# A change to a kernel

A Trainium2 kernel in raw Bass. Each change is traced through the code before it is run; then its result is given, and at the end why.

## The inputs

From the reference program:

~~~python
kernel_name = 'mk_conv_preact_d2_conv_nchw128_r2_3a5c0e'
~~~

The reference program's inputs, by name, type and shape:

~~~text
x: float32 [8, 64, 80, 80]
L0_conv_w_off: float32 [18, 64, 3, 3]
L0_conv_b_off: float32 [18]
L0_conv_w_conv: float32 [64, 64, 3, 3]
L0_conv_b_conv: float32 [64]
L1_conv_gamma: float32 [64]
L1_conv_beta: float32 [64]
L1_conv_w1: float32 [128, 64]
L1_conv_b1: float32 [128]
L1_conv_w2: float32 [64, 128]
L1_conv_b2: float32 [64]
~~~

## The kernel

This version passes the check below. Parts that the changes do not touch are left out, as marked.

~~~python
import itertools
from contextlib import ExitStack
import numpy as np
import concourse.bass as bass
from concourse import mybir
F32 = mybir.dt.float32
BF16 = mybir.dt.bfloat16
F16 = mybir.dt.float16
I32 = mybir.dt.int32
ALU = mybir.AluOpType
ACT = mybir.ActivationFunctionType
AX = mybir.AxisListType
N_IMG, C, H, W = 8, 64, 80, 80
PAIRS = N_IMG // 2
PX = H * W
P = 2 * C
TAPS = 9
GEN = 9
HID = 2 * C
HP, WP = H + 2, W + 2
BAND = 8
BANDS = H // BAND
BPX = BAND * W
TILES = BPX // 128
NT = BANDS * TILES
ROWS = 4
CPX = ROWS * W
CHUNKS = H // ROWS
# ... lines 29 to 34 stand in the diff
LN_SHIFT = 2.0 ** 30
# ... lines 36 to 43 stand in the diff
def constants():
    c = np.zeros((P, N_CONST), np.float32)
    def put(name, a):
        c[:a.shape[0], _COLS[name][0]:_COLS[name][1]] = a
# ... lines 48 to 50 left out
    row = np.arange(2 * OFFC)
    sel = np.zeros((P, 4))
# ... lines 53 to 57 left out
    blk = np.zeros((P, 32))
# ... lines 59 to 61 left out
    for name, part in (("hash_hi", code // 256 * 256), ("hash_lo", code % 256)):
        m = np.zeros((P, 32))
        m[k, k // C] = np.tile(part, 2)
        put(name, m)
# ... lines 66 to 79 stand in the diff
        self.eng, self.sem, self.base, self.n = eng, sem, 0, 0
    def link(self, ins):
        ins.then_inc(self.sem, 1)
        self.n += 1
        self.eng.wait_ge(self.sem, self.base + self.n)
# ... lines 85 to 87 left out
        self.per = per
    def end(self, iterations):
# ... lines 90 to 96 stand in the diff
        def sem(name):
            return ctx.enter_context(nc.semaphore(name))
        cst = sb("cst", [P, N_CONST])
        def const(name, rows=P):
            a, b = _COLS[name]
            return cst[0:rows, a:b]
# ... lines 103 to 110 left out
        vec = sb("vec", [P, 8])
        b_conv, gamma, beta, b1, b2 = (vec[:, k:k + 1] for k in range(5))
# ... lines 113 to 119 stand in the diff
        zbuf = sb("zbuf", [P, HP * WP])
        gat = sb("gat", [P, 2, TILES, 2, 2 * ENTRY])
# ... lines 122 to 127 left out
        hsum = sb("hsum", [P, 2, BAND * (W // 2)])
# ... lines 129 to 132 left out
        enh = sb("enh", [P, PX])
        at = 0
# ... lines 135 to 144 left out
        stats = sb("stats", [P, CHUNKS * 6])
        stats_a = sb("stats_a", [P, 16 * 6])
        sv = sb("sv", [P, 24])
        sa = sb("sa", [P, 24])
        pos = sb("pos", [P, NT * 2, 2])
        cell = sb("cell", [P, NT * 2, 2])
        tent = sb("tent", [P, 2, NT * 2, 2])
        ent = sb("ent", [P, NT * 2])
# ... lines 153 to 178 stand in the diff
        setup_dve = sem("setup_dve"); setup_pe = sem("setup_pe"); ready = sem("ready"); pool_zero = sem("pool_zero"); table_zero = sem("table_zero")
        x_in = [sem(f"x_in{k}") for k in range(2)]
        dve = sem("dve"); act_own = sem("act_own")
        grp_in = sem("grp_in"); grp_out = sem("grp_out"); ln_in = sem("ln_in"); ln_out = sem("ln_out")
        norm_a = sem("norm_a"); norm_b = sem("norm_b")
        g_ok = sem("g_ok"); z_ps = sem("z_ps"); z_sb = sem("z_sb"); t_ps = sem("t_ps"); tok_ok = sem("tok_ok")
        tok_out = [sem(f"tok_out{k}") for k in range(2)]
        z_shift = sem("z_shift"); off_ps = sem("off_ps"); idx_ok = sem("idx_ok")
        staged = [sem(f"staged{k}") for k in range(2)]
        gat_in = [sem(f"gat_in{k}") for k in range(2)]
        corners_ok = sem("corners_ok"); high_ok = sem("high_ok"); wtok_ok = sem("wtok_ok"); biased = sem("biased"); w_ps = sem("w_ps"); w_sb = sem("w_sb"); w_end = sem("w_end")
# ... lines 190 to 200 stand in the diff
        def sweep(eng, step, own=None, links=0):
            step(0, 0, 0, 0)
# ... lines 203 to 210 left out
        def rows(buf, first, n=BAND, width=W, col=0, wide=W):
            return buf[:, bass.ds(first * wide, n * wide)].rearrange("p (r w) -> p r w", w=wide)[:, :, col:col + width]
# ... lines 213 to 220 stand in the diff
                sp.dma_start(conv_raw[half * C:(half + 1) * C, :],
                             w_conv_d.rearrange("o c a b -> o (c a b)")).then_inc(w_in, 16)
                sp.dma_start(w1_raw[:, half, :], w1_d).then_inc(w_in, 16)
# ... lines 224 to 231 left out
            for q in range(PAIRS):
                for im in range(2):
                    a = im * IMG_ENTRIES
                    sp.dma_start(tables[q][a:a + W, 0:C], zbuf[0:W, 0:C]).then_inc(table_zero, 16)
                    sp.dma_start(tables[q][a + PX:a + PX + W, C:2 * C], zbuf[0:W, 0:C]).then_inc(table_zero, 16)
            for q in ROUNDS:
                cur, last, nxt = 0 <= q < PAIRS, q >= 1, q + 1 < PAIRS
                if last:
                    with sp.Fori(0, BANDS // 2) as i:
                        for u in range(2):
                            at = (i * 2 + u) * BPX
# ... lines 243 to 249 stand in the diff
                with sp.Fori(0, BANDS // 2) as i:
                    for u in range(2):
                        if nxt:
                            sp.wait_ge(tok_ok, AHEAD + BANDS * (q + 1) + i * 2 + u + 1)
# ... lines 254 to 263 left out
                if nxt:
                    sp.wait_ge(z_sb, AHEAD + CHUNKS * (q + 2))
                    for t in range(TAPS):
                        dy, dx = t // 3, t % 3
                        src = zbuf[t:2 * OFFC:TAPS, :].rearrange("p (h w) -> p h w", w=WP)[:, dy:dy + H, dx:dx + W]
                        sp.dma_start(zbuf[64 + t:64 + 2 * OFFC:TAPS, 0:PX].rearrange("p (h w) -> p h w", w=W), src)\
                          .then_inc(z_shift, 16)
                if cur:
                    for u in range(2):
                        sp.wait_ge(m_out[u], AHEAD + 16 * 3 * (BANDS // 2) * (q + 1))
# ... lines 274 to 279 stand in the diff
            for counter in (biased, z_ps, t_ps, wtok_ok, z_sb, tok_ok, w_sb, w_ps, x1_ok, m_ps, m_sb, feat_ok, h_sb, f_ps, y_ok, r_done, conv_ps, *tok_out, *m_out):
                pool.sem_inc(counter, AHEAD)
# ... lines 282 to 291 stand in the diff
                    pool.wait_ge(tok_out[k], AHEAD + 16 * 4 * (BANDS // 2) * (q + 1))
                before = (BANDS // 2) * q
# ... lines 294 to 307 left out
        def _(act):
# ... lines 309 to 316 left out
            for q in ROUNDS:
                cur, last, nxt = 0 <= q < PAIRS, q >= 1, q + 1 < PAIRS
                x = xb[q % 2]
                def relu(b, k):
# ... lines 321 to 324 left out
                    for im in range(2):
                        ins = nc.scalar.activation(hid[:, im, :], ps[:, 4 + im, 0:CPX], ACT.Relu, bias=b1)
                    ins.then_inc(h_sb, 1)
                def step(b, n, u, behind):
                    if last:
                        relu(b, 0)
                    if cur:
                        act.wait_ge(corners_ok, BANDS * q + b + 1)
                        act.wait_ge(w_ps, AHEAD + BANDS * q + b - 1)
                        act.wait_ge(c_in, 16)
# ... lines 335 to 341 stand in the diff
                    if cur:
# ... lines 343 to 350 left out
                        for im in range(2):
                            ins = nc.scalar.activation(wring[:, u, im, 1:1 + BAND, 1:1 + W], image[:, im], ACT.Copy)
# ... lines 353 to 376 left out
                with act.Fori(0, BANDS // 2) as i:
                    for u in range(2):
                        at = (i * 2 + u) * BPX
                        band = BANDS * q + i * 2 + u
                        band_a = BANDS * (q + 1) + i * 2 + u
                        if nxt:
# ... lines 383 to 392 stand in the diff
                            nc.scalar.activation(d_band[:, u, :], d_band[:, u, :], ACT.Abs)
                            nc.scalar.activation(s_band[:, u, :], src, ACT.Sign, bias=sv[:, 8:9], scale=sv[:, 7:8])
                            nc.scalar.activation(q_band[:, u, :], src, ACT.Square, bias=sv[:, 8:9], scale=sv[:, 7:8]).then_inc(feat_ok, 1)
# ... lines 396 to 402 left out
                        if cur:
                            nc.scalar.activation(enh[:, bass.ds(at, BPX)], src, ACT.Identity,
                                                 bias=sv[:, 16:17], scale=sv[:, 15:16]).then_inc(enh_ok, 1)
                            act.wait_ge(m_out[u], AHEAD + 16 * 3 * ((BANDS // 2) * q + i))
                            for k in range(2):
                                act.wait_ge(m_ps, AHEAD + 2 * band + k + 1)
                                act.wait_ge(c_in, 16)
                                nc.scalar.activation(m_band[:, u, k * CPX:(k + 1) * CPX], ps[0:96, 2 + k, 0:CPX],
                                                     ACT.Copy).then_inc(m_sb, 1)
# ... lines 412 to 427 stand in the diff
                    nc.scalar.activation(rn[:, 2], rn[:, 1], ACT.Exp, scale=-0.5).then_inc(r_act, 1)
                    act.wait_ge(r_dve, (before + i) * 5 + 4)
                    nc.scalar.activation(sel[:, 0], sim[:, :, :], ACT.Exp).then_inc(r_act, 1)
        @block.vector
        def _(v):
            own = Chain(v, dve)
            def link(ins):
                own.link(ins)
# ... lines 436 to 449 left out
            for o in range(2):
                link(nc.vector.tensor_scalar(sv[:, 22 + o:23 + o], sv[:, 20 + o:21 + o], 1.0 / TAPS, None, ALU.mult))
                link(nc.vector.tensor_scalar(grid_b[:, :, o], const("grid").rearrange("p (t o) -> p t o", o=2)[:, :, o],
                                             sv[:, 22 + o:23 + o], None, ALU.add))
# ... lines 454 to 459 stand in the diff
            link(nc.vector.scalar_tensor_tensor(out=conv_scale[:, 0:1], in0=conv_scale[:, 1:2], scalar=-1.0, in1=conv_scale[:, 0:1],
# ... lines 461 to 464 left out
            for a in range(2):
                ins = nc.vector.tensor_scalar(dup[:, :, a, :], conv_raw[0:C, :].rearrange("p (c t) -> p t c", t=TAPS),
# ... lines 467 to 495 left out
            for q in ROUNDS:
                cur, last, nxt = 0 <= q < PAIRS, q >= 1, q + 1 < PAIRS
                x, other = xb[q % 2], xb[(q + 1) % 2]
# ... lines 499 to 505 stand in the diff
                def output(b, k):
                    chunk = b * 2 + k
                    v.wait_ge(f_ps, AHEAD + CHUNKS * (q - 1) + chunk + 1)
# ... lines 509 to 520 stand in the diff
                                                 hs[:, :, 0, :], hs[:, :, 1, :], ALU.add))
# ... lines 522 to 551 left out
                if cur:
# ... lines 553 to 558 left out
                    nc.vector.tensor_copy(sv[:, 18:20], sv[:, 0:2]).then_inc(grp_in, 1)
                    link(nc.vector.tensor_copy(xd[:, 1:41, 0:42:41], xd[:, 1:41, 1:41:39]))
                    link(nc.vector.tensor_copy(xd[:, 0:42:41, :], xd[:, 1:41:39, :]))
                if nxt:
# ... lines 563 to 569 stand in the diff
                    link(nc.vector.bn_aggr(sa[:, 0:2], stats_a[:, :]))
# ... lines 571 to 591 left out
                    nc.vector.tensor_scalar(blk_r[:, :], const("blk"), sv[:, 7:8], None, ALU.mult).then_inc(norm_b, 1)
                    v.wait_ge(wtok_ok, AHEAD + BANDS * (q + 1))
                with v.Fori(0, BANDS // 2) as i:
                    if cur:
                        own.loop(i, 8)
                    for u in range(2):
                        band = BANDS * q + i * 2 + u
                        if cur:
# ... lines 600 to 607 left out
                            for a in range(2):
# ... lines 609 to 615 stand in the diff
                            v.wait_ge(tok_out[u], AHEAD + 16 * 4 * ((BANDS // 2) * (q + 1) + i))
                            nc.vector.tensor_copy(tok[:, u].rearrange("p t i c -> p (t i c)"),
                                                  flat[:, 6 * u * 512:6 * u * 512 + BPX]).then_inc(tok_ok, 1)
# ... lines 619 to 655 left out
                nc.vector.tensor_scalar(diag[:, 0:4], const("ident", 4)[:, 0:4], diag[:, 4:5], None, ALU.mult).then_inc(sm_dve, 1)
# ... lines 657 to 667 left out
                link(nc.vector.tensor_scalar(kmap[:], kmap[:], MAGIC, MAGIC, ALU.add, ALU.subtract))
# ... lines 669 to 707 stand in the diff
                    def rlink(ins):
                        k_own[0] += 1
                        ins.then_inc(r_own, 1)
# ... lines 711 to 730 stand in the diff
                    for _ in range(2):
                        rlink(nc.vector.tensor_tensor(rn[:, 3], rn[:, 2], rn[:, 2], ALU.mult))
                        rlink(nc.vector.tensor_tensor(rn[:, 3], rn[:, 3], rn[:, 0], ALU.mult))
                        rlink(nc.vector.tensor_scalar(rn[:, 3], rn[:, 3], -0.5, 1.5, ALU.mult, ALU.add))
# ... lines 735 to 776 stand in the diff
                pe.wait_ge(grp_in, n + 1)
                nc.tensor.matmul(ps[:, bank, 0:2], const("group"), t[:, 18:20], start=True, stop=True).then_inc(grp_out, 1)
            pe.wait_ge(c_in, 16)
            ident = const("ident")
            pe.wait_ge(ready, 1)
            for t in range(TAPS):
                ins = nc.tensor.transpose(ps[:, t // 8, (t % 8) * C:(t % 8 + 1) * C], conv_dup[:, t * P:(t + 1) * P],
# ... lines 784 to 787 left out
            nc.tensor.transpose(ps[:, 2, 0:C], w2_raw[:, :], const("ident", C)[:, 0:C]).then_inc(setup_pe, 1)
            pe.wait_ge(ready, 2)
            for q in ROUNDS:
# ... lines 791 to 877 left out
                if nxt:
                    pe.wait_ge(tok_ok, AHEAD + BANDS * (q + 2))
                    pe.wait_ge(z_shift, 16 * TAPS * (q + 2))
                    for n in range(NT):
                        ins = nc.tensor.matmul(ps[:, 6, 4 * n:4 * n + 4], zbuf[64:64 + 2 * OFFC, n * P:(n + 1) * P],
                                               cst[64:64 + 2 * OFFC, _COLS["selz"][0]:_COLS["selz"][1]], start=True, stop=True)
                    ins.then_inc(off_ps, 1)
                if not cur:
                    continue
                pe.wait_ge(sm_dve, 5 * q + 1)
                nc.tensor.transpose(ps[0:4, 7, 0:H], mm[:, 0:4], const("ident", H)[:, 0:H]).then_inc(sm_pe, 1)
# ... lines 889 to 923 stand in the diff
        "L1_conv_w1", "L1_conv_b1", "L1_conv_w2", "L1_conv_b2"]
def kernel(**inputs):
# ... lines 926 to 928 left out
    arrays, args = {}, []
    for name in _INS:
# ... lines 931 to 934 left out
        args.append(nc.dram_tensor(name, a.shape, F32, kind="ExternalInput").ap())
    arrays["consts"] = constants()
# ... lines 937 to 942 stand in the diff
    return r.results[0]["y"].reshape(N_IMG, C, H, W)
~~~

## The check

Each version is built for the chip and then run in the instruction-level simulator with its race detector on. The run must end, and the outputs must be finite and agree with the reference within bounds. A version can fail by a data race, a semaphore race, a deadlock, NaN or inf, wrong values, a read of memory that it has not written, or a refusal by the build. The simulator fills memory that was never written with NaN and refuses most reads of bytes that still belong to an earlier tile.

## Change 1, to the kernel above

~~~diff
--- before.py
+++ after.py
@@ -29,6 +29,11 @@
 EPS = 1e-5
 ENTRY = 2 * C
 IMG_ENTRIES = W + PX
+X0 = W + 1
+SEG = 16
+SPR = W // SEG
+SLOTS = P // SEG
+NSEG = H * SPR + SLOTS
 AHEAD = 64
 MAGIC = 12582912.0
 OFFC = 2 * TAPS
@@ -36,8 +41,8 @@
 _COLS = {}
 _n = 0
 for _name, _w in [("ident", P), ("group", P), ("selz", 4), ("grid", NT * 2), ("blk", 32), ("hash_hi", 32),
-                  ("hash_lo", 32), ("tri", H), ("pair", H), ("iota", H), ("hval", 1), ("one", 1),
-                  ("lower", GEN * GEN), ("rowmask", HP)]:
+                  ("hash_lo", 32), ("tri", H), ("pair", H), ("iota", NSEG), ("place", 1 + SPR), ("one", 1),
+                  ("lower", GEN * GEN), ("frame", HP)]:
     _COLS[_name] = (_n, _n + _w)
     _n += _w
 N_CONST = _n
@@ -66,14 +71,14 @@
     h = np.arange(H)
     put("tri", (h[:, None] < h[None, :]) * 1.0)
     put("pair", (h[:, None] == h[None, :]) * 1.0 + (h[:, None] + 1 == h[None, :]))
-    put("iota", np.tile(h, (P, 1)))
-    put("hval", h[:, None])
+    put("iota", np.tile(np.arange(NSEG), (P, 1)))
+    put("place", np.concatenate([h[:, None], np.tile(np.arange(SPR), (H, 1))], 1))
     put("one", np.ones((P, 1)))
     j = np.arange(GEN)
     put("lower", np.tile((j[None, :] < j[:, None]).reshape(1, -1) * 1.0, (P, 1)))
     m = np.ones((P, HP))
     m[:, [0, -1]] = 0.0
-    put("rowmask", m)
+    put("frame", m)
     return c
 class Chain:
     def __init__(self, eng, sem):
@@ -90,7 +95,7 @@
         assert self.n == self.per, (self.n, self.per)
         self.base, self.n = self.saved
         self.n += iterations * self.per
-def program(nc, x_d, w_off_d, b_off_d, w_conv_d, b_conv_d, gamma_d, beta_d, w1_d, b1_d, w2_d, b2_d, const_d, tables, sums, out_d):
+def program(nc, x_d, w_off_d, b_off_d, w_conv_d, b_conv_d, gamma_d, beta_d, w1_d, b1_d, w2_d, b2_d, const_d, tables, sums, kmap_d, out_d):
     with ExitStack() as ctx:
         def sb(name, shape, dt=F32):
             return ctx.enter_context(nc.sbuf_tensor(name, shape, dt))
@@ -113,7 +118,7 @@
         grid_b = sb("grid_b", [P, NT, 2])
         hash_lhs = sb("hash_lhs", [P, 2, 32], BF16)
         blk_bf = sb("blk_bf", [P, 32], BF16)
-        xb = [sb(f"xb{k}", [P, HP * W]) for k in range(2)]
+        xb = [sb(f"xb{k}", [P, X0 + PX + 2 * W]) for k in range(2)]
         g_band = sb("g_band", [P, 2, BPX])
         d_band = sb("d_band", [P, 2, BPX])
         m_band = sb("m_band", [96, 2, BPX])
@@ -153,26 +158,33 @@
         maps = sb("maps", [H, 4, 2, W])
         fl = sb("fl", [H, 2, 2, W])
         kmap = sb("kmap", [H, 2, W])
-        kcol = sb("kcol", [H, 2, H])
+        counts_b = sb("counts_b", [P, 2])
+        seg = sb("seg", [H, 5, SPR])
+        segi = sb("segi", [H, 2, 2, SPR])
+        place = sb("place", [H, 1 + SPR], BF16)
         mm = sb("mm", [H, 12])
         diag = sb("diag", [4, 8])
         ones4 = sb("ones4", [4, H])
-        hot = sb("hot", [H, H + 1])
-        lst = sb("lst", [1, H + 2], I32)
+        hot = sb("hot", [H, SPR, NSEG], BF16)
+        lst = sb("lst", [1, 2, NSEG], I32)
+        runs = sb("runs", [1, 2], I32)
         cum = sb("cum", [1, 2])
         blk_r = sb("blk_r", [P, 32])
-        grow = sb("grow", [P, 3, WP])
-        gsq = d_band[:].rearrange("p u n -> p (u n)")[:, GEN * W:GEN * W + 3 * WP].rearrange("p (a w) -> p a w", a=3)
-        prod = d_band[:].rearrange("p u n -> p (u n)")[:, 0:GEN * W].rearrange("p (j w) -> p j w", w=W)
-        rn = sb("rn", [H, 6, GEN, 2])
-        sim = sb("sim", [H, 2, GEN])
-        cmp = sb("cmp", [H, 2, 2, GEN, GEN])
-        sel = sb("sel", [H, 6, 2, GEN])
-        dent = sb("dent", [H, 2, 2])
-        wrep = m_band[0:H].rearrange("p u n -> p (u n)")[:, 0:GEN * P].rearrange("p (j i c) -> p j i c", j=GEN, i=2)
-        agg = hsum[:, 1, 0:2 * W].rearrange("p (a w) -> p a w", a=2)
+        patch = sb("patch", [P, SLOTS, 3, SEG + 2])
+        prod = d_band[:].rearrange("p u n -> p (u n)")[:, 0:GEN * P].rearrange("p (j w) -> p j w", w=P)
+        rn = sb("rn", [P, 6, GEN, 2])
+        sim = sb("sim", [P, 2, GEN])
+        cmp = sb("cmp", [P, 2, 2, GEN, GEN])
+        sel = sb("sel", [P, 6, 2, GEN])
+        dent = sb("dent", [P, 2, 2])
+        wrep = sb("wrep", [P, GEN, 2, C])
+        gsq = wrep[:].rearrange("p j i c -> p j (i c)")
+        agg = sb("agg", [P, 2, P])
         def windows(dy):
-            return bass.AP(grow[:].tensor, grow[:, dy, 0:1].offset, [list(grow[:].ap[0]), [1, 3], [1, W]])
+            return bass.AP(patch[:].tensor, patch[:, 0, dy, 0:1].offset,
+                           [list(patch[:].ap[0]), [1, 3], [3 * (SEG + 2), SLOTS], [1, SEG]])
+        def split_pixels(t):
+            return t.rearrange("p j (s w) -> p j s w", s=SLOTS)
         ps = ctx.enter_context(nc.psum_tensor("ps", [P, 8, 512], F32))
         flat = ps[:, :, :].rearrange("p b n -> p (b n)")
         c_in = sem("c_in"); w_in = sem("w_in")
@@ -190,11 +202,11 @@
         conv_ps = sem("conv_ps"); x1_ok = sem("x1_ok")
         d_ok = sem("d_ok"); feat_ok = sem("feat_ok"); m_ps = sem("m_ps"); m_sb = sem("m_sb"); enh_ok = sem("enh_ok")
         maps_in = sem("maps_in")
-        sm_pe = sem("sm_pe"); sm_dve = sem("sm_dve"); lst_ok = sem("lst_ok")
+        sm_pe = sem("sm_pe"); sm_dve = sem("sm_dve"); lst_ok = sem("lst_ok"); kmap_ok = sem("kmap_ok"); kmap_out = sem("kmap_out"); counts_in = sem("counts_in")
         r_act = sem("r_act"); r_dve = sem("r_dve"); r_pe = sem("r_pe"); r_own = sem("r_own"); r_done = sem("r_done")
         ln_r = sem("ln_r")
         h_ps = sem("h_ps"); h_sb = sem("h_sb"); f_ps = sem("f_ps"); y_ok = sem("y_ok")
-        y_out = sem("y_out"); r_done2 = sem("r_done2")
+        y_out = sem("y_out"); r_done2 = sem("r_done2"); r_rows = sem("r_rows")
         m_out = [sem(f"m_out{k}") for k in range(2)]
         block = ctx.enter_context(nc.Block())
         ROUNDS = range(-1, PAIRS + 1)
@@ -213,8 +225,8 @@
         @block.sync
         def _(sp):
             sp.dma_start(cst[:, :], const_d).then_inc(c_in, 16)
-            sp.dma_start(xb[0][:, W:W + PX], x_d[0]).then_inc(x_in[0], 16)
-            sp.dma_start(xb[1][:, W:W + PX], x_d[1]).then_inc(x_in[1], 16)
+            sp.dma_start(xb[0][:, X0:X0 + PX], x_d[0]).then_inc(x_in[0], 16)
+            sp.dma_start(xb[1][:, X0:X0 + PX], x_d[1]).then_inc(x_in[1], 16)
             for half in range(2):
                 sp.dma_start(w_off_raw[half * C:(half + 1) * C, :].rearrange("c (o t) -> c o t", t=TAPS),
                              w_off_d.rearrange("o c a b -> c o (a b)")).then_inc(w_in, 16)
@@ -243,7 +255,7 @@
                             sp.wait_ge(y_ok, AHEAD + CHUNKS * (q - 1) + (i * 2 + u) * 2 + 2)
                             sp.dma_start(out_d[q - 1][:, bass.ds(at, BPX)], enh[:, bass.ds(at, BPX)]).then_inc(y_out, 16)
                             if nxt:
-                                sp.dma_start(xb[(q + 1) % 2][:, bass.ds(at + W, BPX)], x_d[q + 1][:, bass.ds(at, BPX)])\
+                                sp.dma_start(xb[(q + 1) % 2][:, bass.ds(at + X0, BPX)], x_d[q + 1][:, bass.ds(at, BPX)])\
                                   .then_inc(x_in[(q + 1) % 2], 16)
                 if q == PAIRS:
                     continue
@@ -274,6 +286,20 @@
                     for k, (kind, shift) in enumerate(((0, 0), (1, 0), (2, 0), (1, 1))):
                         sp.dma_start(maps[0:H - shift, k], sums[kind][:, shift * W:PX].rearrange("i (h w) -> h i w", w=W))\
                           .then_inc(maps_in, 16)
+                    sp.wait_ge(kmap_ok, q + 1)
+                    sp.dma_start(kmap_d.rearrange("i (h w) -> h i w", w=W), kmap[:, :, :]).then_inc(kmap_out, 16)
+                    sp.wait_ge(lst_ok, q + 1)
+                    runs_here = sp.value_load(runs[0:1, 0:1], min_val=1, max_val=NSEG // SLOTS)
+                    before = sp.value_load(runs[0:1, 1:2], min_val=0, max_val=NSEG // SLOTS * PAIRS)
+                    sp.wait_ge(kmap_out, 16 * (q + 1))
+                    with sp.Fori(0, runs_here) as i:
+                        for slot in range(SLOTS):
+                            h = sp.value_load(lst[0:1, 0, bass.ds(i * SLOTS + slot, 1)], min_val=0, max_val=H - 1)
+                            g = sp.value_load(lst[0:1, 1, bass.ds(i * SLOTS + slot, 1)], min_val=0, max_val=SPR - 1)
+                            if slot == 0:
+                                sp.wait_ge(r_done, AHEAD + before + i)
+                            sp.dma_start(counts_b[slot * SEG:(slot + 1) * SEG, :],
+                                         kmap_d[:, bass.ds(h * W + g * SEG, SEG)].rearrange("i n -> n i")).then_inc(counts_in, 16)
             sp.wait_ge(y_out, 16 * BANDS * PAIRS)
         @block.gpsimd
         def _(pool):
@@ -282,10 +308,10 @@
             nc.gpsimd.memset(zbuf[:, :], 0.0).then_inc(pool_zero, 1)
             nc.gpsimd.memset(wring[:], 0.0).then_inc(pool_zero, 1)
             nc.gpsimd.memset(zeros[:, :], 0.0).then_inc(pool_zero, 1)
-            nc.gpsimd.memset(grow[:, :, :], 0.0).then_inc(pool_zero, 1)
+            nc.gpsimd.memset(patch[:], 0.0).then_inc(pool_zero, 1)
             for k in range(2):
-                nc.gpsimd.memset(xb[k][:, 0:W], 0.0).then_inc(pool_zero, 1)
-                nc.gpsimd.memset(xb[k][:, W + PX:], 0.0).then_inc(pool_zero, 1)
+                nc.gpsimd.memset(xb[k][:, 0:X0], 0.0).then_inc(pool_zero, 1)
+                nc.gpsimd.memset(xb[k][:, X0 + PX:], 0.0).then_inc(pool_zero, 1)
             for q in range(PAIRS):
                 pool.wait_ge(idx_ok, q + 1)
                 for k in range(2):
@@ -335,7 +361,7 @@
                         nc.scalar.activation(wsplit[:, u, :, :, 0, :].rearrange("p t i c -> p (t i) c"),
                                              gat[:, u].rearrange("p t i (k c) -> p (t i) k c", k=2)[:, :, 0, 0:C],
                                              ACT.Copy).then_inc(high_ok, 1)
-                        xs = x[:, bass.ds(b * BPX + W, BPX)]
+                        xs = x[:, bass.ds(b * BPX + X0, BPX)]
                         nc.scalar.activation(xs, xs, ACT.Identity, bias=b_conv).then_inc(biased, 1)
                     if last:
                         relu(b, 1)
@@ -383,10 +409,10 @@
                             act.wait_ge(z_ps, AHEAD + 2 * (band_a - 1))
                             act.wait_ge(t_ps, AHEAD + band_a - 1)
                             act.wait_ge(c_in, 16)
-                            nc.scalar.activation(g_band[:, u, :], xb[(q + 1) % 2][:, bass.ds(at + W, BPX)], ACT.Identity,
+                            nc.scalar.activation(g_band[:, u, :], xb[(q + 1) % 2][:, bass.ds(at + X0, BPX)], ACT.Identity,
                                                  bias=sa[:, 8:9], scale=sa[:, 7:8]).then_inc(g_ok, 1)
                         if cur:
-                            src = x[:, bass.ds(at + W, BPX)]
+                            src = x[:, bass.ds(at + X0, BPX)]
                             act.wait_ge(m_ps, AHEAD + 2 * (band - 1))
                             act.wait_ge(d_ok, band + 1)
                             act.wait_ge(c_in, 16)
@@ -412,16 +438,21 @@
                 if not cur:
                     continue
                 act.wait_ge(lst_ok, q + 1)
-                count = act.value_load(lst[0:1, H:H + 1], min_val=1, max_val=H)
-                before = act.value_load(lst[0:1, H + 1:H + 2], min_val=0, max_val=H * PAIRS)
-                with act.Fori(0, count) as i:
-                    h = act.value_load(lst[0:1, bass.ds(i, 1)], min_val=0, max_val=H - 1)
+                runs_here = act.value_load(runs[0:1, 0:1], min_val=1, max_val=NSEG // SLOTS)
+                before = act.value_load(runs[0:1, 1:2], min_val=0, max_val=NSEG // SLOTS * PAIRS)
+                with act.Fori(0, runs_here) as i:
                     act.wait_ge(r_done, AHEAD + before + i)
-                    act.wait_ge(lst_ok, q + 1)
-                    nc.scalar.activation(grow[:, :, 1:1 + W], rows(x, h, 3), ACT.Identity,
-                                         bias=sv[:, 8:9], scale=sv[:, 7:8]).then_inc(r_act, 1)
+                    for slot in range(SLOTS):
+                        h = act.value_load(lst[0:1, 0, bass.ds(i * SLOTS + slot, 1)], min_val=0, max_val=H - 1)
+                        g = act.value_load(lst[0:1, 1, bass.ds(i * SLOTS + slot, 1)], min_val=0, max_val=SPR - 1)
+                        act.wait_ge(lst_ok, q + 1)
+                        ins = nc.scalar.activation(patch[:, slot], x[:, bass.ds(h * W + g * SEG + X0 - W - 1, 3 * W)].rearrange(
+                            "p (r w) -> p r w", w=W)[:, :, 0:SEG + 2], ACT.Identity, bias=sv[:, 8:9], scale=sv[:, 7:8])
+                    ins.then_inc(r_act, 1)
                     act.wait_ge(r_dve, (before + i) * 5 + 1)
-                    nc.scalar.activation(gsq[:, :, :], grow[:, :, :], ACT.Square).then_inc(r_act, 1)
+                    for dy in range(3):
+                        ins = nc.scalar.activation(split_pixels(gsq[:, 3 * dy:3 * dy + 3]), windows(dy), ACT.Square)
+                    ins.then_inc(r_act, 1)
                     act.wait_ge(r_dve, (before + i) * 5 + 3)
                     nc.scalar.activation(rn[:, 1], rn[:, 0], ACT.Ln, scale=LN_SHIFT).then_inc(ln_r, 1)
                     act.wait_ge(ln_r, before + i + 1)
@@ -454,6 +485,7 @@
             link(nc.vector.tensor_copy(hash_lhs[:, 0, :], const("hash_hi")))
             link(nc.vector.tensor_copy(hash_lhs[:, 1, :], const("hash_lo")))
             link(nc.vector.tensor_copy(blk_bf[:, :], const("blk")))
+            link(nc.vector.tensor_copy(place[:, :], const("place", H)))
             link(nc.vector.tensor_copy(ident_h[:, :], const("ident")))
             link(nc.vector.tensor_reduce(conv_scale[:, 0:1], conv_raw[:, :], AX.X, ALU.max))
             link(nc.vector.tensor_reduce(conv_scale[:, 1:2], conv_raw[:, :], AX.X, ALU.min))
@@ -499,7 +531,7 @@
                 def residual(b, k):
                     chunk = b * 2 + k
                     v.wait_ge(conv_ps, AHEAD + CHUNKS * q + chunk + 1)
-                    xs = x[:, bass.ds(chunk * CPX + W, CPX)]
+                    xs = x[:, bass.ds(chunk * CPX + X0, CPX)]
                     v.wait_ge(biased, AHEAD + BANDS * q + b + 1)
                     nc.vector.scalar_tensor_tensor(out=xs, in0=ps[:, 2 + k, 0:CPX], scalar=conv_scale[:, 2:3], in1=xs,
                                                    op0=ALU.mult, op1=ALU.add).then_inc(x1_ok, 1)
@@ -509,12 +541,12 @@
                     y = enh[:, bass.ds(chunk * CPX, CPX)]
                     link(nc.vector.scalar_tensor_tensor(out=y, in0=ps[:, 6 + k, 0:CPX], scalar=b2, in1=y,
                                                         op0=ALU.add, op1=ALU.add))
-                    nc.vector.tensor_tensor(y, y, other[:, bass.ds(chunk * CPX + W, CPX)], ALU.add).then_inc(y_ok, 1)
+                    nc.vector.tensor_tensor(y, y, other[:, bass.ds(chunk * CPX + X0, CPX)], ALU.add).then_inc(y_ok, 1)
                 def measure(b):
                     v.wait_ge(x1_ok, AHEAD + CHUNKS * q + b * 2 + 2)
                     for k in range(2):
-                        nc.vector.bn_stats(stats[:, bass.ds((b * 2 + k) * 6, 6)], x[:, bass.ds((b * 2 + k) * CPX + W, CPX)])
-                    img = x[:, bass.ds(b * BPX + W, BPX)].rearrange("p (n b) -> p n b", b=2)
+                        nc.vector.bn_stats(stats[:, bass.ds((b * 2 + k) * 6, 6)], x[:, bass.ds((b * 2 + k) * CPX + X0, CPX)])
+                    img = x[:, bass.ds(b * BPX + X0, BPX)].rearrange("p (n b) -> p n b", b=2)
                     link(nc.vector.tensor_tensor(hsum[:, 0, :], img[:, :, 0], img[:, :, 1], ALU.add))
                     hs = hsum[:, 0, :].rearrange("p (h a w) -> p h a w", a=2, w=W // 2)
                     link(nc.vector.tensor_tensor(xd[:, bass.ds(b * (BAND // 2) + 1, BAND // 2), 1:41],
@@ -563,7 +595,7 @@
                     v.wait_ge(x_in[(q + 1) % 2], 16 * (1 + BANDS * ((q + 1) // 2)))
                     with v.Fori(0, 4) as i:
                         for k in range(4):
-                            ins = nc.vector.bn_stats(stats_a[:, bass.ds((i * 4 + k) * 6, 6)], other[:, bass.ds((i * 4 + k) * 400 + W, 400)])
+                            ins = nc.vector.bn_stats(stats_a[:, bass.ds((i * 4 + k) * 6, 6)], other[:, bass.ds((i * 4 + k) * 400 + X0, 400)])
                         own.loop(i, 1)
                         link(ins)
                         own.end(4)
@@ -609,7 +641,7 @@
                                 link(nc.vector.scalar_tensor_tensor(out=db[:, :, :, a], in0=up[:, u, :, 1:41], scalar=3.0,
                                                                     in1=up[:, u, :, 2 * a:2 * a + 40], op0=ALU.mult, op1=ALU.add))
                             nc.vector.scalar_tensor_tensor(out=d_band[:, u, :], in0=d_band[:, u, :], scalar=-1.0 / 64,
-                                                           in1=x[:, bass.ds((i * 2 + u) * BPX + W, BPX)], op0=ALU.mult,
+                                                           in1=x[:, bass.ds((i * 2 + u) * BPX + X0, BPX)], op0=ALU.mult,
                                                            op1=ALU.add).then_inc(d_ok, 1)
                         if nxt:
                             v.wait_ge(t_ps, AHEAD + BANDS * (q + 1) + i * 2 + u + 1)
@@ -669,39 +701,52 @@
                 link(nc.vector.tensor_scalar(kmap[:], kmap[:], 0.0, None, ALU.max))
                 link(nc.vector.tensor_scalar(fl[:, 0], fl[:, 0], 0.9, None, ALU.is_gt))
                 link(nc.vector.tensor_tensor(kmap[:], kmap[:], fl[:, 0], ALU.mult))
-                link(nc.vector.tensor_scalar(kmap[:], kmap[:], 1.0, float(GEN), ALU.add, ALU.min))
+                nc.vector.tensor_scalar(kmap[:], kmap[:], 1.0, float(GEN), ALU.add, ALU.min).then_inc(kmap_ok, 1)
+                v.wait_ge(kmap_ok, q + 1)
                 link(nc.vector.tensor_scalar(fl[:, 0], kmap[:], 1.0, None, ALU.is_gt))
                 link(nc.vector.tensor_scalar(fl[:, 1], maps[:, 2], 1e-20, None, ALU.is_lt))
                 link(nc.vector.tensor_tensor(fl[:, 0], fl[:, 0], fl[:, 1], ALU.max))
                 code, below = maps[:, 1], maps[:, 3]
+                def mark_both():
+                    for a in range(2):
+                        link(nc.vector.tensor_tensor(fl[:, 0, :, a:W - 1 + a], fl[:, 0, :, a:W - 1 + a], fl[:, 1, :, 0:W - 1], ALU.max))
+                def mark_segments(n):
+                    link(nc.vector.tensor_reduce(segi[:, n], fl[:, 0].rearrange("p i (s w) -> p i s w", w=SEG), AX.X, ALU.max))
+                    return nc.vector.tensor_tensor(seg[:, n], segi[:, n, 0], segi[:, n, 1], ALU.max)
                 link(nc.vector.tensor_tensor(fl[:, 1, :, 0:W - 1], code[:, :, 0:W - 1], code[:, :, 1:W], ALU.is_equal))
-                link(nc.vector.tensor_tensor(fl[:, 0, :, 0:W - 1], fl[:, 0, :, 0:W - 1], fl[:, 1, :, 0:W - 1], ALU.max))
-                link(nc.vector.tensor_reduce(mm[:, 0:1], fl[:, 0].rearrange("p i w -> p (i w)"), AX.X, ALU.max))
+                mark_both()
+                link(mark_segments(0))
                 link(nc.vector.tensor_tensor(fl[:, 0], code, below, ALU.is_equal))
                 for a, b in ((0, 1), (1, 0)):
                     link(nc.vector.tensor_tensor(fl[:, 1, :, 0:W - 1], code[:, :, a:W - 1 + a], below[:, :, b:W - 1 + b], ALU.is_equal))
-                    link(nc.vector.tensor_tensor(fl[:, 0, :, 0:W - 1], fl[:, 0, :, 0:W - 1], fl[:, 1, :, 0:W - 1], ALU.max))
-                nc.vector.tensor_reduce(mm[:, 1:2], fl[:, 0].rearrange("p i w -> p (i w)"), AX.X, ALU.max).then_inc(sm_dve, 1)
+                    mark_both()
+                mark_segments(1).then_inc(sm_dve, 1)
                 v.wait_ge(sm_pe, 5 * q + 3)
-                link(nc.vector.tensor_copy(kcol[:].rearrange("p i h -> p (i h)"), ps[0:H, 7, 0:2 * H]))
-                nc.vector.tensor_scalar(hot[:, H:H + 1], ps[0:H, 7, 2 * H:2 * H + 1], 1.0, None, ALU.min).then_inc(sm_dve, 1)
+                nc.vector.tensor_scalar(seg[:, 2], ps[0:H, 7, 0:SPR], 1.0, None, ALU.min).then_inc(sm_dve, 1)
                 v.wait_ge(sm_dve, 5 * q + 4)
                 v.wait_ge(sm_pe, 5 * q + 4)
-                link(nc.vector.tensor_copy(mm[:, 2:3], ps[0:H, 7, 0:1]))
-                nc.vector.tensor_scalar(hot[:, 0:H], const("iota", H), mm[:, 2:3], hot[:, H:H + 1], ALU.is_equal, ALU.mult)\
-                    .then_inc(sm_dve, 1)
+                link(nc.vector.tensor_reduce(seg[:, 3, 0:1], ps[0:H, 7, 0:SPR], AX.X, ALU.add))
+                for n in range(1, SPR):
+                    link(nc.vector.tensor_tensor(seg[:, 3, n:n + 1], seg[:, 3, n - 1:n], seg[:, 2, n - 1:n], ALU.add))
+                for n in range(SPR):
+                    ins = nc.vector.tensor_scalar(hot[:, n, :], const("iota", H), seg[:, 3, n:n + 1], seg[:, 2, n:n + 1],
+                                                  ALU.is_equal, ALU.mult)
+                ins.then_inc(sm_dve, 1)
                 v.wait_ge(sm_pe, 5 * q + 5)
-                link(nc.vector.tensor_copy(lst[:, 0:H], ps[0:1, 7, 0:H]))
-                link(nc.vector.tensor_scalar(lst[:, H:H + 1], ps[0:1, 7, H:H + 1], 1.0, None, ALU.max))
-                link(nc.vector.tensor_copy(lst[:, H + 1:H + 2], cum[:, 0:1]))
-                link(nc.vector.tensor_copy(cum[:, 1:2], lst[:, H:H + 1]))
+                link(nc.vector.tensor_copy(lst[:, 0], ps[0:1, 7, 0:NSEG]))
+                link(nc.vector.tensor_copy(lst[:, 1], ps[0:1, 6, 0:NSEG]))
+                link(nc.vector.tensor_reduce(cum[:, 1:2], ps[0:1, 5, 0:SPR], AX.X, ALU.add))
+                link(nc.vector.tensor_scalar(cum[:, 1:2], cum[:, 1:2], (SLOTS - 1) / 2, 1.0 / SLOTS, ALU.add, ALU.mult))
+                link(nc.vector.tensor_scalar(cum[:, 1:2], cum[:, 1:2], MAGIC, MAGIC, ALU.add, ALU.subtract))
+                link(nc.vector.tensor_scalar(cum[:, 1:2], cum[:, 1:2], 1.0, None, ALU.max))
+                link(nc.vector.tensor_copy(runs[:, 0:1], cum[:, 1:2]))
+                link(nc.vector.tensor_copy(runs[:, 1:2], cum[:, 0:1]))
                 nc.vector.tensor_tensor(cum[:, 0:1], cum[:, 0:1], cum[:, 1:2], ALU.add).then_inc(lst_ok, 1)
                 v.wait_ge(lst_ok, q + 1)
-                count = v.value_load(lst[0:1, H:H + 1], min_val=1, max_val=H)
-                before = v.value_load(lst[0:1, H + 1:H + 2], min_val=0, max_val=H * PAIRS)
+                runs_here = v.value_load(runs[0:1, 0:1], min_val=1, max_val=NSEG // SLOTS)
+                before = v.value_load(runs[0:1, 1:2], min_val=0, max_val=NSEG // SLOTS * PAIRS)
                 v.wait_ge(enh_ok, BANDS * (q + 1))
-                with v.Fori(0, count) as i:
-                    h = v.value_load(lst[0:1, bass.ds(i, 1)], min_val=0, max_val=H - 1)
+                with v.Fori(0, runs_here) as i:
                     row = before + i
                     LINKS = 25
                     k_own = [0]
@@ -711,20 +756,29 @@
                         v.wait_ge(r_own, row * LINKS + k_own[0])
                     v.wait_ge(r_act, row * 4 + 1)
                     v.wait_ge(lst_ok, q + 1)
-                    nc.vector.tensor_tensor(grow[:, :, 1:1 + W], grow[:, :, 1:1 + W],
-                                            const("rowmask")[:, bass.ds(h, 3)].unsqueeze(2).broadcast_to([P, 3, W]),
-                                            ALU.mult).then_inc(r_dve, 1)
+                    for slot in range(SLOTS):
+                        h = v.value_load(lst[0:1, 0, bass.ds(i * SLOTS + slot, 1)], min_val=0, max_val=H - 1)
+                        g = v.value_load(lst[0:1, 1, bass.ds(i * SLOTS + slot, 1)], min_val=0, max_val=SPR - 1)
+                        nc.vector.tensor_tensor(patch[:, slot], patch[:, slot],
+                                                const("frame")[:, bass.ds(h, 3)].unsqueeze(2).broadcast_to([P, 3, SEG + 2]),
+                                                ALU.mult).then_inc(r_rows, 1)
+                    for slot in range(SLOTS):
+                        g = v.value_load(lst[0:1, 1, bass.ds(i * SLOTS + slot, 1)], min_val=0, max_val=SPR - 1)
+                        v.wait_ge(r_rows, row * SLOTS + slot + 1)
+                        ins = nc.vector.tensor_tensor(patch[:, slot], patch[:, slot],
+                                                      const("frame")[:, bass.ds(g * SEG, SEG + 2)].unsqueeze(1).broadcast_to([P, 3, SEG + 2]),
+                                                      ALU.mult)
+                    ins.then_inc(r_dve, 1)
                     v.wait_ge(r_dve, row * 5 + 1)
-                    center = grow[:, 1, 1:1 + W]
+                    center = patch[:, :, 1, 1:1 + SEG]
                     for dy in range(3):
-                        win = windows(dy)
-                        ins = nc.vector.tensor_tensor(prod[:, 3 * dy:3 * dy + 3, :], win,
-                                                      center.unsqueeze(1).broadcast_to([P, 3, W]), ALU.mult)
+                        ins = nc.vector.tensor_tensor(split_pixels(prod[:, 3 * dy:3 * dy + 3, :]), windows(dy),
+                                                      center.unsqueeze(1).broadcast_to([P, 3, SLOTS, SEG]), ALU.mult)
                     ins.then_inc(r_dve, 1)
                     v.wait_ge(r_pe, row * 2 + 1)
-                    dots = ps[0:H, 6, 0:2 * GEN]
+                    dots = ps[:, 6, 0:2 * GEN]
                     rlink(nc.vector.tensor_copy(rn[:, 5].rearrange("p j i -> p (j i)"), dots))
-                    nc.vector.tensor_scalar(rn[:, 0].rearrange("p j i -> p (j i)"), ps[0:H, 6, 2 * GEN:4 * GEN], 1e-24, None,
+                    nc.vector.tensor_scalar(rn[:, 0].rearrange("p j i -> p (j i)"), ps[:, 6, 2 * GEN:4 * GEN], 1e-24, None,
                                             ALU.max).then_inc(r_dve, 1)
                     v.wait_ge(r_act, row * 4 + 3)
                     rlink(nc.vector.tensor_scalar(rn[:, 2], rn[:, 2], LN_SHIFT ** 0.5, None, ALU.mult))
@@ -735,42 +789,48 @@
                         rlink(nc.vector.tensor_tensor(rn[:, 2], rn[:, 2], rn[:, 3], ALU.mult))
                     rlink(nc.vector.tensor_tensor(rn[:, 4], rn[:, 5], rn[:, 2], ALU.mult))
                     nc.vector.tensor_tensor(sim[:].rearrange("p i j -> p j i"), rn[:, 4],
-                                            rn[:, 2, GEN // 2, :].unsqueeze(1).broadcast_to([H, GEN, 2]), ALU.mult).then_inc(r_dve, 1)
+                                            rn[:, 2, GEN // 2, :].unsqueeze(1).broadcast_to([P, GEN, 2]), ALU.mult).then_inc(r_dve, 1)
                     v.wait_ge(r_dve, row * 5 + 4)
-                    s_i = sim[:].unsqueeze(2).broadcast_to([H, 2, GEN, GEN])
-                    s_j = sim[:].unsqueeze(3).broadcast_to([H, 2, GEN, GEN])
+                    s_i = sim[:].unsqueeze(2).broadcast_to([P, 2, GEN, GEN])
+                    s_j = sim[:].unsqueeze(3).broadcast_to([P, 2, GEN, GEN])
                     rlink(nc.vector.tensor_tensor(cmp[:, 0], s_i, s_j, ALU.is_gt))
                     rlink(nc.vector.tensor_tensor(cmp[:, 1], s_i, s_j, ALU.is_equal))
-                    low = const("lower", H)
+                    low = const("lower")
                     for im in range(2):
                         rlink(nc.vector.tensor_tensor(cmp[:, 1, im].rearrange("p a b -> p (a b)"),
                                                       cmp[:, 1, im].rearrange("p a b -> p (a b)"), low, ALU.mult))
                     rlink(nc.vector.tensor_tensor(cmp[:, 0], cmp[:, 0], cmp[:, 1], ALU.add))
                     rlink(nc.vector.tensor_reduce(sel[:, 1], cmp[:, 0], AX.X, ALU.add))
+                    v.wait_ge(counts_in, 16 * SLOTS * (row + 1))
                     rlink(nc.vector.tensor_tensor(sel[:, 2], sel[:, 1],
-                                                  kcol[:, :, bass.ds(h, 1)].broadcast_to([H, 2, GEN]), ALU.is_lt))
+                                                  counts_b[:, :].unsqueeze(2).broadcast_to([P, 2, GEN]), ALU.is_lt))
                     v.wait_ge(r_act, row * 4 + 4)
                     rlink(nc.vector.tensor_tensor(sel[:, 3], sel[:, 2], sel[:, 0], ALU.mult))
                     rlink(nc.vector.tensor_reduce(dent[:, 0], sel[:, 3], AX.X, ALU.add))
                     rlink(nc.vector.tensor_scalar(dent[:, 1], dent[:, 0], 1e-8, None, ALU.add))
                     rlink(nc.vector.reciprocal(dent[:, 0], dent[:, 1]))
-                    rlink(nc.vector.tensor_tensor(sel[:, 4], sel[:, 3], dent[:, 0].unsqueeze(2).broadcast_to([H, 2, GEN]), ALU.mult))
+                    rlink(nc.vector.tensor_tensor(sel[:, 4], sel[:, 3], dent[:, 0].unsqueeze(2).broadcast_to([P, 2, GEN]), ALU.mult))
                     nc.vector.tensor_copy(wrep[:].rearrange("p j i c -> p i j c"),
-                                          sel[:, 4].unsqueeze(3).broadcast_to([H, 2, GEN, C])).then_inc(r_dve, 1)
+                                          sel[:, 4].unsqueeze(3).broadcast_to([P, 2, GEN, C])).then_inc(r_dve, 1)
                     v.wait_ge(r_pe, row * 2 + 2)
                     for dy in range(3):
-                        win = windows(dy)
-                        ins = nc.vector.tensor_tensor(prod[:, 3 * dy:3 * dy + 3, :],
-                                                      ps[:, dy, 0:3 * W].rearrange("p (j w) -> p j w", w=W), win, ALU.mult)
+                        ins = nc.vector.tensor_tensor(split_pixels(prod[:, 3 * dy:3 * dy + 3, :]),
+                                                      split_pixels(ps[:, dy, 0:3 * P].rearrange("p (j w) -> p j w", w=P)), windows(dy), ALU.mult)
                         if dy == 2:
                             rlink(ins)
                     rlink(nc.vector.tensor_reduce(agg[:, 0], prod[:].rearrange("p j w -> p w j"), AX.X, ALU.add))
                     assert k_own[0] == LINKS, k_own
                     v.wait_ge(lst_ok, q + 1)
-                    nc.vector.tensor_scalar(agg[:, 1], center, sv[:, 14:15], beta, ALU.mult, ALU.add).then_inc(r_done2, 1)
+                    nc.vector.tensor_scalar(agg[:, 1].rearrange("p (s w) -> p s w", s=SLOTS), center, sv[:, 14:15], beta,
+                                            ALU.mult, ALU.add).then_inc(r_done2, 1)
                     v.wait_ge(r_done2, row + 1)
-                    v.wait_ge(lst_ok, q + 1)
-                    nc.vector.tensor_tensor(enh[:, bass.ds(h * W, W)], agg[:, 0], agg[:, 1], ALU.add).then_inc(r_done, 1)
+                    for slot in range(SLOTS):
+                        h = v.value_load(lst[0:1, 0, bass.ds(i * SLOTS + slot, 1)], min_val=0, max_val=H - 1)
+                        g = v.value_load(lst[0:1, 1, bass.ds(i * SLOTS + slot, 1)], min_val=0, max_val=SPR - 1)
+                        v.wait_ge(lst_ok, q + 1)
+                        px = slice(slot * SEG, (slot + 1) * SEG)
+                        ins = nc.vector.tensor_tensor(enh[:, bass.ds(h * W + g * SEG, SEG)], agg[:, 0, px], agg[:, 1, px], ALU.add)
+                    ins.then_inc(r_done, 1)
         @block.tensor
         def _(pe):
             def group_mean(n, t, bank):
@@ -889,35 +949,35 @@
                 pe.wait_ge(sm_dve, 5 * q + 2)
                 nc.tensor.matmul(ps[0:H, 7, 0:4], ones4[:, :], diag[:, 0:4], start=True, stop=True).then_inc(sm_pe, 1)
                 pe.wait_ge(sm_dve, 5 * q + 3)
-                for im in range(2):
-                    nc.tensor.transpose(ps[0:H, 7, im * H:(im + 1) * H], kmap[:, im, :], const("ident", H)[:, 0:H])
-                nc.tensor.matmul(ps[0:H, 7, 2 * H:2 * H + 1], const("ident", H)[:, 0:H], mm[:, 0:1], start=True, stop=False, skip_group_check=True)
-                nc.tensor.matmul(ps[0:H, 7, 2 * H:2 * H + 1], const("pair", H), mm[:, 1:2], start=False, stop=True, skip_group_check=True)\
-                    .then_inc(sm_pe, 1)
+                nc.tensor.matmul(ps[0:H, 7, 0:SPR], const("ident", H)[:, 0:H], seg[:, 0], start=True, stop=False)
+                nc.tensor.matmul(ps[0:H, 7, 0:SPR], const("pair", H), seg[:, 1], start=False, stop=True).then_inc(sm_pe, 1)
                 pe.wait_ge(sm_dve, 5 * q + 4)
-                nc.tensor.matmul(ps[0:H, 7, 0:1], const("tri", H), hot[:, H:H + 1], start=True, stop=True).then_inc(sm_pe, 1)
+                nc.tensor.matmul(ps[0:H, 7, 0:SPR], const("tri", H), seg[:, 2], start=True, stop=True).then_inc(sm_pe, 1)
                 pe.wait_ge(sm_dve, 5 * q + 5)
-                nc.tensor.matmul(ps[0:1, 7, 0:H], const("hval", H), hot[:, 0:H], start=True, stop=True)
-                nc.tensor.matmul(ps[0:1, 7, H:H + 1], const("one", H), hot[:, H:H + 1], start=True, stop=True).then_inc(sm_pe, 1)
+                for n in range(SPR):
+                    nc.tensor.matmul(ps[0:1, 7, 0:NSEG], place[:, 0:1], hot[:, n, :], start=(n == 0), stop=(n == SPR - 1))
+                for n in range(SPR):
+                    nc.tensor.matmul(ps[0:1, 6, 0:NSEG], place[:, 1 + n:2 + n], hot[:, n, :], start=(n == 0), stop=(n == SPR - 1))
+                nc.tensor.matmul(ps[0:1, 5, 0:SPR], const("one", H), seg[:, 2], start=True, stop=True).then_inc(sm_pe, 1)
                 pe.wait_ge(lst_ok, q + 1)
-                count = pe.value_load(lst[0:1, H:H + 1], min_val=1, max_val=H)
-                before = pe.value_load(lst[0:1, H + 1:H + 2], min_val=0, max_val=H * PAIRS)
-                with pe.Fori(0, count) as i:
+                runs_here = pe.value_load(runs[0:1, 0:1], min_val=1, max_val=NSEG // SLOTS)
+                before = pe.value_load(runs[0:1, 1:2], min_val=0, max_val=NSEG // SLOTS * PAIRS)
+                with pe.Fori(0, runs_here) as i:
                     row = before + i
                     pe.wait_ge(r_act, row * 4 + 2)
                     pe.wait_ge(r_dve, row * 5 + 2)
                     pe.wait_ge(lst_ok, q + 1)
                     for j in range(GEN):
-                        nc.tensor.matmul(ps[0:H, 6, 2 * j:2 * j + 2], prod[:, j, :], const("blk")[:, 0:2], start=True, stop=True)
+                        nc.tensor.matmul(ps[:, 6, 2 * j:2 * j + 2], prod[:, j, :], const("blk")[:, 0:2], start=True, stop=True)
                     for j in range(GEN):
-                        ins = nc.tensor.matmul(ps[0:H, 6, 2 * GEN + 2 * j:2 * GEN + 2 * j + 2], gsq[:, j // 3, j % 3:j % 3 + W],
+                        ins = nc.tensor.matmul(ps[:, 6, 2 * GEN + 2 * j:2 * GEN + 2 * j + 2], gsq[:, j, :],
                                                const("blk")[:, 0:2], start=True, stop=True)
                     ins.then_inc(r_pe, 1)
                     pe.wait_ge(r_dve, row * 5 + 5)
                     pe.wait_ge(lst_ok, q + 1)
                     for j in range(GEN):
-                        ins = nc.tensor.matmul(ps[:, j // 3, (j % 3) * W:(j % 3 + 1) * W], wrep[:, j].rearrange("p i c -> p (i c)"),
-                                               const("ident", H)[:, 0:H], start=True, stop=True)
+                        ins = nc.tensor.matmul(ps[:, j // 3, (j % 3) * P:(j % 3 + 1) * P], wrep[:, j].rearrange("p i c -> p (i c)"),
+                                               ident, start=True, stop=True)
                     ins.then_inc(r_pe, 1)
                     pe.wait_ge(r_done, AHEAD + row + 1)
 _INS = ["x", "L0_conv_w_off", "L0_conv_b_off", "L0_conv_w_conv", "L0_conv_b_conv", "L1_conv_gamma", "L1_conv_beta",
@@ -937,6 +997,7 @@
     args.append(nc.dram_tensor("consts", (P, N_CONST), F32, kind="ExternalInput").ap())
     args.append([nc.dram_tensor(f"table{q}", (2 * IMG_ENTRIES, ENTRY), F32).ap() for q in range(PAIRS)])
     args.append(nc.dram_tensor("sums", (3, 2, PX), F32).ap())
+    args.append(nc.dram_tensor("kmap_d", (2, PX), F32).ap())
     out = nc.dram_tensor("y", (PAIRS, P, PX), F32, kind="ExternalOutput").ap()
     program(nc, *args, out)
     r = run(nc, [arrays], core_ids=[0])
~~~

### Trace

1. The hunks in order.
   - Constants: `X0 = 81`, `SEG = 16`, `SPR = 5`, `SLOTS = 8`, `NSEG = 408`. `iota` has 408 columns, `hval` becomes `place`, `rowmask` becomes `frame`.
   - `xb` is resized to 81+6400+160 = 6641 columns, and the uses of offset `W` become `X0`.
   - Buffers: `counts_b`, `seg`, `segi`, `place`, bf16 `hot`, two-row `lst`, `runs`, `patch`, own `wrep` and `agg`; `gsq` moves onto `wrep`. Row-side tensors grow from H to P partitions.
   - Semaphores: `kmap_ok`, `kmap_out`, `counts_in`, `r_rows`.
   - Sync: writes `kmap_d`, then loads counts for each slot.
   - Pool: memsets of `patch` and the `xb` borders.
   - Scalar: eight patch activations and three squares.
   - Vector: segment marks, list, runs, masks, scatter to `enh`.
   - Tensor: banks 7, 6 and 5 for the list; 128-pixel matmuls in the run.

2. Borders of `xb`. The patch read starts at `h*W + g*SEG + X0 - W - 1`, which is h*80+g*16. For (0,0) it covers 0..239. For (79,4) it starts at 6384 and the slice ends at 6624, under 6641. The last element kept is 6384+160+17 = 6561. The memsets write 0..80 and 6481..6640, and the DMAs write 81..6480, so each byte has a writer. Both old border memsets survive one for one, as does that of `grow`, so the count on `pool_zero` is unchanged.

3. Do reads across a row's edge leak wrong pixels? For g=0, column 0 holds the previous row's pixel 79. The second mask takes `frame[g*SEG : +18]`, with frame[0]=0. For g=4 it ends at index 81, also 0. The row mask with h=79 reaches index 81 too. Both dimensions are 80, so one vector serves both.

4. In-place masks. The first loop increments `r_rows` eight times a run. The second waits for `row * SLOTS + slot + 1`: 1..8 in row 0, 57..64 in row 7. That orders each in-place read behind its slot's write. The last of them increments `r_dve`, and `v.wait_ge(r_dve, row * 5 + 1)` follows. The Trainium skill calls the Vector queue strict FIFO but says a read after a write needs a semaphore; it is there.

5. Shapes of the windows. `windows(dy)` has strides 1, 54, 1 and counts 3, 8, 16, giving slot*54+dy*18+dx+w, the intended element. Three free dimensions match `cmp`'s existing operands. `prod` needs 1152 of `d_band`'s 1280 floats. Its new tail lies in the u=1 half, which the old `prod` and `gsq` already entered.

6. `gsq` on `wrep`. Scalar writes `gsq` after `r_done` of the previous run, which follows the PE's second read. Vector overwrites it as `wrep` after `v.wait_ge(r_pe, row * 2 + 1)`, the completion of the `gsq` matmuls. The alias closes.

7. List construction by hand. `seg[:, 3, 0]` is the sum over earlier rows; four linked adds give the prefix within the row. The largest index is 399, inside 408. `hot` and `place` are both bf16 and values up to 79 are exact. Each output is 408 fp32, 1632 bytes of a 2048-byte bank. The five-matmul groups run one after another in separate banks, so no `first_mm` clears another group's bits, the hazard the Trainium skill describes for PSUM.
   Five increments of `sm_dve` and five of `sm_pe` remain per pair. Bank 7 is rewritten only after Vector's next `sm_dve`.

8. Banks 5 and 6. `relu` reads bank 5 on Scalar. The `h_sb` wait on the PE is left out, but the second layer's matmul needs `hid`. `off_ps` reads of bank 6 are in omitted lines; the old run loop wrote bank 6 at nearly the same point. After the list, PE waits `lst_ok`, which follows Vector's reads of 7, 6 and 5. Nothing printed puts another reader there.

9. Run count. The formula rounds (total+3.5)/8: total 0 gives 0.4375, then max gives 1; 1 gives 0.5625, so 1; 8 gives 1.4375, so 1; 9 gives 1.5625, so 2; 400 gives 50.4375, so 50. The last list index is 399, and the builder's bound is 50*8+7 = 407.

10. Padding slots hold h=0, g=0, since no `hot` matches. They compute segment (0,0) correctly, counts included, as each slot loads its own. Several slots may then write `enh[:, 0:16]` back to back with no wait. Is this a race? The values are equal and the Vector queue is strict FIFO. How the detector rates two such writes is not shown; this stays a residual risk.

11. DMA chain. `kmap_ok` follows the final `kmap`; the store follows it, and `sp.wait_ge(kmap_out, 16 * (q + 1))` precedes the loads. Each run adds 8*16 = 128, and Vector waits `16 * SLOTS * (row + 1)`: 128, 256, and so on. Only the full sum passes, so the shared semaphore the Trainium skill warns of is not read at a partial value. The next run's loads wait `r_done` at `AHEAD + before + i`, after Vector's read of `counts_b`. The next pair's `kmap` and `kmap_d` writes follow Vector's last `counts_in` wait, and at least one run always exists. No cycle: Sync needs run i-1 done, Vector needs only run i's loads.

12. The load `rearrange("i n -> n i")` yields 16 partitions by 2 elements with a DRAM step of 6400. The Trainium skill says this costs one descriptor per element, not that it is illegal. Partition starts are slot*16 on dim 0.

13. Matmul side. `prod[:, j, :]` is 128 by 128, so dots land on pixel partition slot*16+w, the same layout as `counts_b`. `wrep[:, j]` against `ident` returns channels by pixels, 384 columns in each of banks 0..2. `r_act` still has 4 increments a run, `r_dve` 5, `r_pe` 2, and the rlinks stay 25.

14. Marks. `mark_both` flags w and w+1 for each match; `pair` spreads to the lower row. Both diagonals are covered as supersets. `kmap > 1` and small norms stay flagged, so no needed pixel is dropped.

15. Builder limits. Growth is about 15 KiB per partition (`wrep` 4608, `hot` 3756, `lst` 2936, `const` 1332, `agg` 1024, `patch` 744, `xb` 648); the total cannot be formed. The 40 slot `value_load` calls per pair on Vector raise register use; whether registers are released is not shown.

16. Weighing. No certain fault was met. The riskiest new access is the load into `counts_b` and its read, closed by `v.wait_ge(counts_in, 16 * SLOTS * (row + 1))` and the `r_done` wait. Residual risks are a build refusal over registers or space, then the duplicate padding writes. The forecast is a pass.

Verdict before the run: it passes the check (chance of passing: 70 in 100).

### Result

The version was refused by the build.

~~~text
ValueError: Your last dimension for kmap_d ap.ap=[[1, 16], [6400, 2]] isn't contiguous! This results in O(n) DMAs for 1 element each. Fix or silence with `dma_start(..., allow_slow_non_contiguous=True)` or `with nc.allow_non_contiguous_dma(reason=...)`, which add [1, 1] padding
  line 1002, in kernel: program(nc, *args, out)
  line 225, in program: @block.sync
  line 301, in _: sp.dma_start(counts_b[slot * SEG:(slot + 1) * SEG, :],
~~~

## Trying a fix

The message refuses the load into `counts_b[slot * SEG:(slot + 1) * SEG, :]`. Its source pattern for `kmap_d` is `[[1, 16], [6400, 2]]`: 16 pixels at step 1, then the two images at step PX = 6400. Step 12 of the trace derived this same pattern, but took it for a slow legal load. The change set it off by declaring `kmap_d` as `(2, PX)`, image first, and turning it with `rearrange("i n -> n i")`. A repair has to keep the two counts of one pixel side by side in DRAM. Turning only the store would move the slip there, because `kmap` is `[H, 2, W]` and its image step is W. So Vector, which can write a stepped output, must lay the counts out pixel first in SBUF. Store and load then both end in a contiguous pair. The `sums` to `maps` loads end in contiguous pixels and need no mending.

~~~diff
--- before.py
+++ after.py
@@ -159,4 +159,5 @@
         fl = sb("fl", [H, 2, 2, W])
         kmap = sb("kmap", [H, 2, W])
+        kmap_px = sb("kmap_px", [H, W, 2])
         counts_b = sb("counts_b", [P, 2])
         seg = sb("seg", [H, 5, SPR])
@@ -288,5 +289,5 @@
                           .then_inc(maps_in, 16)
                     sp.wait_ge(kmap_ok, q + 1)
-                    sp.dma_start(kmap_d.rearrange("i (h w) -> h i w", w=W), kmap[:, :, :]).then_inc(kmap_out, 16)
+                    sp.dma_start(kmap_d.rearrange("(h w) i -> h w i", w=W), kmap_px[:, :, :]).then_inc(kmap_out, 16)
                     sp.wait_ge(lst_ok, q + 1)
                     runs_here = sp.value_load(runs[0:1, 0:1], min_val=1, max_val=NSEG // SLOTS)
@@ -300,5 +301,5 @@
                                 sp.wait_ge(r_done, AHEAD + before + i)
                             sp.dma_start(counts_b[slot * SEG:(slot + 1) * SEG, :],
-                                         kmap_d[:, bass.ds(h * W + g * SEG, SEG)].rearrange("i n -> n i")).then_inc(counts_in, 16)
+                                         kmap_d[bass.ds(h * W + g * SEG, SEG), :]).then_inc(counts_in, 16)
             sp.wait_ge(y_out, 16 * BANDS * PAIRS)
         @block.gpsimd
@@ -702,7 +703,8 @@
                 link(nc.vector.tensor_scalar(fl[:, 0], fl[:, 0], 0.9, None, ALU.is_gt))
                 link(nc.vector.tensor_tensor(kmap[:], kmap[:], fl[:, 0], ALU.mult))
-                nc.vector.tensor_scalar(kmap[:], kmap[:], 1.0, float(GEN), ALU.add, ALU.min).then_inc(kmap_ok, 1)
+                counts_px = kmap_px[:, :, :].rearrange("p w i -> p i w")
+                nc.vector.tensor_scalar(counts_px, kmap[:], 1.0, float(GEN), ALU.add, ALU.min).then_inc(kmap_ok, 1)
                 v.wait_ge(kmap_ok, q + 1)
-                link(nc.vector.tensor_scalar(fl[:, 0], kmap[:], 1.0, None, ALU.is_gt))
+                link(nc.vector.tensor_scalar(fl[:, 0], counts_px, 1.0, None, ALU.is_gt))
                 link(nc.vector.tensor_scalar(fl[:, 1], maps[:, 2], 1e-20, None, ALU.is_lt))
                 link(nc.vector.tensor_tensor(fl[:, 0], fl[:, 0], fl[:, 1], ALU.max))
@@ -998,5 +1000,5 @@
     args.append([nc.dram_tensor(f"table{q}", (2 * IMG_ENTRIES, ENTRY), F32).ap() for q in range(PAIRS)])
     args.append(nc.dram_tensor("sums", (3, 2, PX), F32).ap())
-    args.append(nc.dram_tensor("kmap_d", (2, PX), F32).ap())
+    args.append(nc.dram_tensor("kmap_d", (PX, 2), F32).ap())
     out = nc.dram_tensor("y", (PAIRS, P, PX), F32, kind="ExternalOutput").ap()
     program(nc, *args, out)
~~~

The load becomes 16 rows at step 2 with two contiguous floats, and the store reads and writes contiguous pairs, so this refusal goes. No semaphore count changes; the next pair's write of `kmap_px` follows Vector's full `counts_in` wait, hence the store. `kmap_px` adds 640 bytes per partition. The build stopped inside the Sync block, so registers in the other engines' loops and the duplicate padding writes are still untested; they carry most of the doubt. Chance of passing: 60 in 100.

The patched version failed with a data race.

~~~text
RaceCondition: Single-core race (core 0)
WRITE(enh) without proper synchronization with prior op WRITE(enh) which is DVE instruction #430, but this WRITE is only synchronized with DVE instructions through #424.
Prior Instruction I-7517 : DVE TensorTensor out=[dt.float32@enh_set:R[DVE_tmp_7526][[6400, 128], [1, 16]]] in=[dt.float32@agg_set+80:[[256, 128], [1, 16]], dt.float32@agg_set+208:[[256, 128], [1, 16]]] op=AluOpType.add 
Current Instruction I-7547 : DVE TensorTensor out=[dt.float32@enh_set:R[DVE_tmp_7556][[6400, 128], [1, 16]]] in=[dt.float32@agg_set+96:[[256, 128], [1, 16]], dt.float32@agg_set+224:[[256, 128], [1, 16]]] op=AluOpType.add 
~~~

### A second try, on top of the first

The refusal of the `kmap_d` load is gone; the build ends, and a race that it hid now shows. Both instructions are the scatter into `enh`: `agg_set+80` is slot 5 (5*16) and `agg_set+96` is slot 6. Two slots of a run name the same pixels only as padding, where no `hot` column matches and `h` and `g` are both 0, so both write `enh[:, 0:16]`. Step 10 of the trace left this open. Between them stands only `v.wait_ge(lst_ok, q + 1)`, met long before, so the later write is ordered through #424 and not behind #430. Queue order and equal values do not count. The change's slot loop set this off, for the old body wrote `enh` once per row. A repair can make each slot's write wait for the previous one's completion. Only `ins` of slot 7 has an increment, so the other seven need one. The `patch` and `agg` pieces are disjoint by slot.

~~~diff
--- before.py
+++ after.py
@@ -208,5 +208,5 @@
         ln_r = sem("ln_r")
         h_ps = sem("h_ps"); h_sb = sem("h_sb"); f_ps = sem("f_ps"); y_ok = sem("y_ok")
-        y_out = sem("y_out"); r_done2 = sem("r_done2"); r_rows = sem("r_rows")
+        y_out = sem("y_out"); r_done2 = sem("r_done2"); r_rows = sem("r_rows"); r_slots = sem("r_slots")
         m_out = [sem(f"m_out{k}") for k in range(2)]
         block = ctx.enter_context(nc.Block())
@@ -832,5 +832,9 @@
                         v.wait_ge(lst_ok, q + 1)
                         px = slice(slot * SEG, (slot + 1) * SEG)
+                        if slot > 0:
+                            v.wait_ge(r_slots, row * (SLOTS - 1) + slot)
                         ins = nc.vector.tensor_tensor(enh[:, bass.ds(h * W + g * SEG, SEG)], agg[:, 0, px], agg[:, 1, px], ALU.add)
+                        if slot < SLOTS - 1:
+                            ins.then_inc(r_slots, 1)
                     ins.then_inc(r_done, 1)
         @block.tensor
~~~

Slots 0 to 6 raise `r_slots` seven times a run, and slots 1 to 7 wait for `row * 7 + slot`, which is 1 to 7 in row 0 and 8 to 14 in row 1. Slot 7 still raises `r_done` alone, now behind all the others; the next run is ordered through `r_done` and `r_act`. No wait needs a later increment, so no deadlock arises. Unseen so far are later runs, later pairs and the final values, which leave some doubt. Chance of passing: 80 in 100.

The patched version passed the check.

The run confirms both patches together: the build accepts the pixel-first counts, and the race detector accepts the ordered scatter; the patched version was not run on a chip. The patch cures the refusal and keeps the change. It also orders slots that write disjoint pixels of `enh`, since the destinations are known only at run time. Slots that do meet write equal values, so the second patch changes no result; it supplies the ordering that the detector demands. Try 1's "has to" is too strict: the message itself offers `allow_slow_non_contiguous=True`, which would permit the old pattern. Try 2's "only as padding" is too narrow: a listed segment (0,0) can share a run with padding.

## Why change 1 failed

The message supplies the rule for this kernel in raw Bass: a DMA whose last dimension is not contiguous is refused unless that is explicitly allowed. The Trainium skill's DMA page advises a contiguous last dimension. Before the change, no load of counts existed: the counts reached the selection in the row loop through a PE transpose into `kcol`.

The race has its own rule: two Vector writes that meet on the same bytes need a completion wait or an explicit drain between them for the detector.

On a chip. The build refuses this version, so no program exists and nothing reaches a chip.

The trace in hindsight. Step 12 reached the right line, then closed on the skill giving a cost and no ban. It assumed that a pattern the chip can run is one the builder accepts. The printed code gave a reason for doubt. The DMAs that the starting kernel prints with a `rearrange` keep a contiguous last dimension: `"o c a b -> c o (a b)"` leaves the taps innermost, and `"i (h w) -> h i w"` leaves `w` innermost. The new load swaps the contiguous index out of last place and carries no permission argument. Step 16 then ranked registers and space as the build risks and omitted this one; the final pass shows that neither was a fault.

Step 10 named the second fault but left it as a risk. Step 4 had applied the kindred point for a read after a write: Vector queue order does not stand in for a semaphore. The message shows that the detector holds two writes to the same rule. Equal values do not excuse the pair from the detector either.

To carry over. When a change adds a DMA whose `rearrange` swaps dimensions, write out its [step, count] pairs and check that the last step is 1, or that the call explicitly allows the exception. The builder can refuse a pattern that the Trainium skill's DMA page only calls slow. When destinations read at run time can repeat, through list padding or otherwise, put a completion wait between the writes.
